# A change to a kernel

A Trainium2 kernel in raw Bass. Each change is traced through the code before it is run; then its result is given, and at the end why.

## The inputs

From the reference program:

~~~python
kernel_name = 'mk_conv_preact_d2_conv_nchw256_r2_909901'
_drawn_inputs = setup_inputs
def setup_inputs(seed: int=0):
    np.random.seed(seed)
    _w = jnp.asarray
    def _rec_inputs():
        import jax
        import jax.numpy as jnp
        _gk = jax.random.key(seed)
        x = -0.000125 + 0.9999 * jax.random.normal(jax.random.fold_in(_gk, 1), (2, 128, 128, 128), jnp.float32)
        return x
    x = _rec_inputs()
    def _L0_conv_setup():
        import jax, jax.numpy as jnp
        import numpy as np
        DIM = 128
        NUM_HEADS = 16
        WS = 8
        key = jax.random.key(seed)
        ks = jax.random.split(key, 6)
        B, C, H, W = (2, DIM, 128, 128)
        std = 1.0 / np.sqrt(C)
        x = jax.random.normal(ks[0], (B, C, H, W), dtype=jnp.float32)
        ac_w = jax.random.normal(ks[1], (C,), dtype=jnp.float32) * std
        ac_b = jax.random.normal(ks[2], (C,), dtype=jnp.float32) * 0.01
        qkv_w = jax.random.normal(ks[3], (3 * C, C), dtype=jnp.float32) * std
        proj_w = jax.random.normal(ks[4], (C, C), dtype=jnp.float32) * std
        proj_b = jax.random.normal(ks[5], (C,), dtype=jnp.float32) * 0.01
        return {'x': x, 'ac_w': ac_w, 'ac_b': ac_b, 'qkv_w': qkv_w, 'proj_w': proj_w, 'proj_b': proj_b}
    _L0_conv_all = _L0_conv_setup()
    _L0_conv_in = {k: v for k, v in _L0_conv_all.items() if k in ('ac_w', 'ac_b', 'qkv_w', 'proj_w', 'proj_b')}
    del _L0_conv_all
    def _L1_conv_setup():
        import jax, jax.numpy as jnp
        import numpy as np
        key = jax.random.key(seed)
        k1, k2, k3 = jax.random.split(key, 3)
        B, C, H, Wd = (16, 128, 56, 56)
        inp = jax.random.normal(k1, (B, C, H, Wd), dtype=jnp.float32)
        W = jax.random.normal(k2, (C, C, 3, 3), dtype=jnp.float32) / np.sqrt(C * 9)
        bias = jax.random.uniform(k3, (C, 1, 1), dtype=jnp.float32)
        return {'inp': inp, 'W': W, 'bias': bias}
    _L1_conv_all = _L1_conv_setup()
    _L1_conv_in = {k: v for k, v in _L1_conv_all.items() if k in ('W', 'bias')}
    del _L1_conv_all
    return {'x': x, 'L0_conv_ac_w': _L0_conv_in['ac_w'], 'L0_conv_ac_b': _L0_conv_in['ac_b'], 'L0_conv_qkv_w': _L0_conv_in['qkv_w'], 'L0_conv_proj_w': _L0_conv_in['proj_w'], 'L0_conv_proj_b': _L0_conv_in['proj_b'], 'L1_conv_W': _L1_conv_in['W'], 'L1_conv_bias': _L1_conv_in['bias']}
def setup_inputs(seed=0):
    import zlib
    import numpy as np
    out = dict(_drawn_inputs(seed))
    spreads = {}
    factors = {'L0_conv_ac_b': 40.345, 'L0_conv_proj_b': 5.661}
    for name, (base, spread) in spreads.items():
        noise = np.random.default_rng([zlib.crc32(name.encode()), seed]).standard_normal(out[name].shape)
        drawn = base * np.exp(spread * noise) if base else spread * noise
        out[name] = jnp.asarray(drawn.astype(out[name].dtype))
    for name, factor in factors.items():
        out[name] = (out[name] * factor).astype(out[name].dtype)
    return out
~~~

## The kernel

This version passes the check below. Parts that the changes do not touch are left out, as marked.

~~~python
from contextlib import ExitStack
import concourse.bass as bass
from concourse import mybir
F32 = mybir.dt.float32
F16 = mybir.dt.float16
ALU = mybir.AluOpType
ACT = mybir.ActivationFunctionType
AX = mybir.AxisListType
P = 128
BATCH = 2
C = 128
SIDE = 128
PIX = SIDE * SIDE
HEADS, HD, WS = 16, 8, 8
WIN = WS * WS
GROUPS, GC = 32, 4
EPS = 1e-5
UW = 8
UT = UW * WIN
UCOL = UW * WS
ACROSS = SIDE // UCOL
UNITS = PIX // UT
HR, HG, HJ = 2, 4, 2
PAIRS = UW // 2
EACH = UW // PAIRS
PARTS = 3
ROWS = HJ * HD * PARTS
HROWS = HD * PARTS
HP = HEADS // 2
VC = 4 * HD
HALF = 256
BUFS = 3
FIRST = 5
LAST = 3
G_MAX = 6.0
PAIR_MAX = 4096.0
QKV_SCALE = PAIR_MAX / (G_MAX * C)
CONV_SCALE = 256.0
TINY = 1e-12
CROWS = 8
CUNITS = SIDE // CROWS
XROWS = CROWS + 1
RING = 2 * CROWS + 2
OUTS = 3
WIDE = SIDE + 2
TAPS = 9
PLANES = 4
ROW_TAPS = 3
MATS = PLANES * ROW_TAPS
LOADS = 8
AHEAD = 8
def build(nc, x, ac_w, ac_b, qkv_w, proj_w, proj_b, conv_w, conv_b, out):
    stackd = nc.dram_tensor("stack_scratch", [BUFS, 2, P, PARTS, UT], F16, kind="Internal").ap()
    ctx = ExitStack()
    with ctx:
        def sb(name, shape, dt=F32):
            return ctx.enter_context(nc.sbuf_tensor(name, shape, dt))
# ... lines 58 to 64 left out
        w_hi = sb("w_hi", [P, 3, P], F16)
        w_lo = sb("w_lo", [P, 3, P], F16)
        pw = sb("pw", [P, P])
        c_hi = sb("c_hi", [P, MATS, P], F16)
        c_lo = sb("c_lo", [P, MATS, P], F16)
        adds = sb("adds", [P, HJ, VC])
        ident = sb("ident", [P, P])
        share = sb("share", [P, P])
        vecs = sb("vecs", [P, 4])
        st = sb("st", [P, UNITS, 6])
        sc = sb("sc", [P, 24])
        cf = sb("cf", [P, 12])
        am = sb("am", [P, 8])
        ws = sb("ws", [P, 8])
        m_all = sb("m_all", [P, 2, HEADS, PAIRS])
        m_pair = sb("m_pair", [PAIRS * HEADS, 2, P], F16)
        late_probs = sb("late_probs", [P, 2, 1024])
        work = sb("work", [P, 9984])
        def part(at, n):
            return work[:, at:at + n]
        aff = part(0, 512)
# ... lines 86 to 100 left out
        kept = [late_probs[:, e, :].rearrange("p (r c) -> p r c", r=CROWS) for e in range(2)]
        raw_qkv = part(0, 384).rearrange("p (t c) -> p t c", t=3)
        raw_proj = part(384, 128)
        raw_conv = part(640, C * TAPS).rearrange("p (i k) -> p i k", k=TAPS)
        mixed = part(1792, 2 * ROW_TAPS * C).rearrange("p (m k i) -> p m k i", m=2, k=ROW_TAPS)
        outer = part(2560, ROW_TAPS * C).rearrange("p (k i) -> p k i", k=ROW_TAPS)
        middle = part(2944, ROW_TAPS * C).rearrange("p (k i) -> p k i", k=ROW_TAPS)
        ones = work[0:2, 3328:3328 + P]
        ps = ctx.enter_context(nc.psum_tensor("ps", [P, 8, 512], F32))
        S_B, ST_B, PV_B, GA, GB = 0, 2, 4, 6, 7
        M_B = PV_B + 1
        NORM = 0
        names = {}
        def sem(name, per=1):
            s = ctx.enter_context(nc.semaphore(name))
            names[name] = (s, per)
            return s
# ... lines 118 to 139 left out
        pool_set = sem("pool_set"); pe_step = sem("pe_step"); act_step = sem("act_step")
        dve_step = sem("dve_step"); coef_ready = sem("coef_ready"); pads_zero = sem("pads_zero")
        aggr_done = sem("aggr_done"); gmean_done = sem("gmean_done"); dev_done = sem("dev_done")
        gvar_done = sem("gvar_done"); var_done = sem("var_done"); root_done = sem("root_done")
        amax_done = sem("amax_done"); diag_done = sem("diag_done"); scaled_done = sem("scaled_done")
        COUNTED = [n for n in names if n not in (
            "w_in kept_done pool_set pe_step act_step dve_step coef_ready pads_zero "
            "amax_done diag_done scaled_done aggr_done gmean_done dev_done gvar_done var_done root_done".split()) and not n.startswith("x_in")]
        def after(eng, s, unit, k=None):
            name = next(n for n, (h, _) in names.items() if h is s)
            per = names[name][1]
            eng.wait_ge(s, unit * per + (AHEAD * per + (per if k is None else k)))
        def pixels(u):
            return (u // ACROSS) * WS, (u % ACROSS) * UCOL
        block = ctx.enter_context(nc.Block())
        def iterations(b, one, late=None, at=0):
            for i in range(-FIRST, UNITS + LAST):
                if i == at and late:
                    late()
                one(i, i % BUFS, lambda lead: 0 <= i + lead < UNITS)
# ... lines 160 to 162 left out
        def carries(b, t):
            return b * (CUNITS // 2 - 1) + (t - 1) // 2
        def ring_rows(t):
            at = CROWS * (t % 2)
            return slice(at + (1 if t == 0 else 2), at + RING - CROWS)
        def new_rows(t):
            return slice(0 if t == 0 else 1, XROWS)
        def column(t, s):
            return cx[:, new_rows(t), s:s + SIDE - 1:2]
# ... lines 172 to 177 left out
        def v_columns(c, e, buf):
            return v_ext[64 * c:64 * c + 64, buf, e:UW:2, :, 0:HJ + 1:HJ, HD * c:HD * c + HD]
        A_SLOPE, A_OFF, A_MEAN, C_SLOPE, C_OFF, C_MINUS = 0, 1, 2, 3, 4, 5
        S_QKV, S_CONV, R_QKV, R_CONV, R_EXP, R_RES, R_MINUS = 0, 1, 2, 3, 4, 5, 6
        @block.sync
        def _(sp):
            sp.dma_start(raw_qkv, qkv_w.rearrange("(t d) c -> d t c", t=3)).then_inc(w_in, 16)
# ... lines 185 to 225 left out
                def one(i, m, live):
                    n = i + b * UNITS
                    if live(3):
                        queries_in(n + 3, (m + 3) % BUFS)
                        keys_in(n + 3, (m + 3) % BUFS)
                    if live(2):
                        maxima(n + 2, (m + 2) % BUFS)
                    if live(4):
                        after(sp, q_in, n + 1)
                        write(0, n + 4, (m + 4) % BUFS, q_lo_done, q_sent)
                        after(sp, k_in, n + 1)
                        write(1, n + 4, (m + 4) % BUFS, k_lo_done, k_sent)
# ... lines 238 to 241 left out
                def conv_one(t, top, bottom):
                    n = t + b * CUNITS
                    more = b + 1 < BATCH
                    if more and t == CUNITS - 4:
                        after(sp, cx_done, (b + 1) * CUNITS - 1)
                        sp.wait_ge(kept_done, 2)
                        for e in range(2):
                            refill(CUNITS - 2 + e, x_in[e])
                    after(sp, cadd_done, n)
                    after(sp, out_done, n - 1)
                    sp.dma_start(out[b, :, t * CROWS:t * CROWS + CROWS, :], c_out[n % OUTS][:, :, :]).then_inc(out_done, 16)
                    if more and t < CUNITS - 2:
                        after(sp, cx_done, n + 1)
                        after(sp, next_in, t - 1)
                        refill(t, next_in)
# ... lines 257 to 259 left out
        def _(pool):
# ... lines 261 to 273 left out
            g.affine_select(out=sv, in_=sv, compare_op=ALU.is_ge, fill=0.0,
                            base=0, pattern=[[-GC, GROUPS], [0, GC]], channel_multiplier=1).then_inc(pool_set, 1)
            pool.wait_ge(pool_set, 6)
            g.affine_select(out=sv, in_=sv, compare_op=ALU.is_ge, fill=0.0,
                            base=GC - 1, pattern=[[GC, GROUPS], [0, GC]], channel_multiplier=-1).then_inc(pool_set, 1)
            pool.wait_ge(pool_set, 7)
            g.memset(q_bd[:, :, :, :, :, :].bitcast(F32), 0.0).then_inc(pool_set, 1)
            pool.wait_ge(pool_set, 8)
            g.memset(k_pl[:, :, :, :], -PAIR_MAX).then_inc(pool_set, 1)
            pool.wait_ge(pool_set, 9)
            g.memset(v_ext[:, :, :, :, :, :], 0.0).then_inc(pool_set, 1)
            pool.wait_ge(pool_set, 10)
            g.memset(adds[:, :, :], 0.0).then_inc(pool_set, 1)
            pool.wait_ge(pool_set, 11)
# ... lines 288 to 299 left out
                def one(i, m, live):
                    n = i + b * UNITS
                    if live(-2):
                        quotient(n - 2, 1)
                    if live(3):
                        after(pool, g_hi_done, n + 3)
                        g.tensor_tensor(g_lo[:, (m + 3) % BUFS, :], g32, g_hi[:, (m + 3) % BUFS, :], ALU.subtract).then_inc(g_lo_done, 1)
                    if live(-3):
                        row, col = pixels(i - 3)
                        here = img[:, bass.ds(row, WS), bass.ds(col, UCOL)]
                        after(pool, res_done, n - 3)
                        g.tensor_tensor(here, here, res.rearrange("p (r c) -> p r c", r=WS), ALU.add).then_inc(x1_done, 1)
                    if live(-1):
                        quotient(n - 1, 0)
# ... lines 314 to 329 left out
                def conv_one(t, top, bottom):
                    n = t + b * CUNITS
                    more = b + 1 < BATCH
                    if more and top:
                        after(pool, x1_done, (b + 1) * UNITS - 1)
                        for e in range(2):
                            r0 = (CUNITS - 2 + e) * CROWS
                            g.tensor_copy(kept[e], img[:, r0:r0 + CROWS, :]).then_inc(kept_done, 1)
                        pool.wait_ge(kept_done, 2)
                    if not bottom or not more:
                        residual(t, n, more)
                conv_units(conv_one)
        @block.scalar
        def _(act):
            a = nc.scalar
            for n in COUNTED:
                s, per = names[n]
                act.sem_inc(s, AHEAD * per)
            def root(k):
                act.wait_ge(var_done, k + 1)
                a.activation(sc[:, 5:6], sc[:, 4:5], ACT.Sqrt).then_inc(root_done, 1)
            act.wait_ge(pe_step, 3)
            a.copy(w_hi[:, :, :], ps[:, 0, 0:3 * P].rearrange("p (t d) -> p t d", t=3)).then_inc(act_step, 1)
            act.wait_ge(pe_step, 4)
            a.copy(pw[:, :], ps[:, 1, 0:P]).then_inc(act_step, 1)
            for j in range(MATS // 4):
                act.wait_ge(pe_step, 5 + j)
                a.copy(c_hi[:, 4 * j:4 * j + 4, :], ps[:, 2 + j, :].rearrange("p (t d) -> p t d", d=P)).then_inc(act_step, 1)
            for b in range(BATCH):
                root(2 * b)
                act.preload_act_table_set("natural_log_exp_and_others")
                def exps(d, p):
                    h = p // 2
                    after(act, st_done, d, p + 1)
                    after(act, pv_done, d - 1, 2 * h + 2)
                    a.activation(probs[h][:, p % 2, :], ps[:, ST_B:ST_B + 2, :].rearrange("p w t -> p (w t)"), ACT.Exp,
                                 scale=ws[:, R_EXP:R_EXP + 1]).then_inc(exp_done, 1)
                def guesses(d, h):
                    after(act, pv_done, d, 2 * h + 2)
                    after(act, quot_out, d - 1, h + 1)
                    a.activation(guess[h], ps[:, PV_B + h, HALF:2 * HALF], ACT.Ln).then_inc(ln_done, 1)
                    after(act, ln_done, d, h + 1)
                    a.activation(guess[h], guess[h], ACT.Exp, scale=-1.0).then_inc(guess_done, 1)
                def one(i, m, live):
                    n = i + b * UNITS
                    if live(-1):
                        exps(n - 1, 3)
                    if live(4):
                        after(act, g32_done, n + 4)
                        after(act, v_done, n + 4 - BUFS)
                        a.copy(g_hi[:, (m + 4) % BUFS, :], g32).then_inc(g_hi_done, 1)
                    if live(-2):
                        after(act, proj_done, n - 2)
                        after(act, x1_done, n - 3)
                        a.activation(res.rearrange("p (y n x) -> p n y x", y=WS, n=UW),
                                     ps[:, GB, :].rearrange("p (n y x) -> p n y x", y=WS, n=UW), ACT.Identity,
                                     scale=ws[:, R_RES:R_RES + 1], bias=vecs[:, 2:3]).then_inc(res_done, 1)
                    if live(-1):
                        guesses(n - 1, 1)
                    if live(0):
                        exps(n, 0)
                    if live(2):
                        if b == 0 and i + 2 == 0:
                            act.wait_ge(pool_set, 10)
                        after(act, v_done, n + 2)
                        after(act, pv_done, n + 2 - BUFS)
                        for c, e in ((0, 0), (0, 1), (1, 0), (1, 1)):
                            a.copy(v_columns(c, e, (m + 2) % BUFS), v_heads(c, e)).then_inc(v_out, 1)
                    if live(0):
                        exps(n, 1)
                    if live(3):
                        after(act, k_done, n + 3)
                        after(act, k_sent, n + 2)
                        a.copy(qk[:, 2, :], ps[:, GB, :]).then_inc(k_hi_done, 1)
                    if live(1):
                        after(act, mt_done, n + 1)
                        after(act, m_in, n)
                        a.mul(m_pair[:, 0, :], ps[0:PAIRS * HEADS, M_B, 0:P], 1.0 / PAIR_MAX).then_inc(m_hi_done, 1)
                    if live(3):
                        after(act, q_done, n + 3)
                        after(act, q_sent, n + 2)
                        a.copy(qk[:, 1, :], ps[:, GA, :]).then_inc(q_hi_done, 1)
                    if live(0):
                        exps(n, 2)
                        guesses(n, 0)
                iterations(b, one, late=(lambda: bases(b * CUNITS - 1)) if b else None, at=-FIRST)
                root(2 * b + 1)
                def bases(n):
                    after(act, conv_done, n, 2)
                    after(act, out_done, n - OUTS)
                    for e, (col, bias) in enumerate(((R_CONV, vecs[:, 3:4]), (R_MINUS, cf[:, C_MINUS:C_MINUS + 1]))):
                        a.activation(outputs(c_out[n % OUTS], e), ps[:, PLANES * (n % 2) + 1, :], ACT.Identity,
                                     scale=ws[:, col:col + 1], bias=bias).then_inc(base_out, 1)
                def conv_one(t, top, bottom):
                    n = t + b * CUNITS
                    def normed(t, n):
                        after(act, planes_done, n - 1)
                        last = XROWS - (1 if t == CUNITS - 1 else 0)
                        r = slice(new_rows(t).start, last)
                        a.activation(cx[:, r, 1:1 + SIDE], img[:, t * CROWS + r.start:t * CROWS + r.stop, :],
                                     ACT.Identity, scale=cf[:, C_SLOPE:C_SLOPE + 1], bias=cf[:, C_OFF:C_OFF + 1]).then_inc(cx_done, 1)
                    def high(i, t, n):
                        after(act, planes_done, n, i + 1)
                        if t % 2 == 0:
                            after(act, conv_done, n - 1, i + 1)
                        elif t > 1:
                            after(act, carried, carries(b, t - 2))
                        a.copy(x_hi[:, i, ring_rows(t), :], plane[i][:, new_rows(t), :]).then_inc(x_hi_done, 1)
                    if top:
                        act.wait_ge(coef_ready, 2 * b + 2)
                        normed(t, n)
                        for i in range(PLANES):
                            high(i, t, n)
                        normed(t + 1, n + 1)
                    if not top:
                        bases(n - 1)
                    if not bottom:
                        for i in range(PLANES):
                            high(i, t + 1, n + 1)
                    if t + 2 < CUNITS:
                        normed(t + 2, n + 2)
                    if bottom and b + 1 == BATCH:
                        bases(n)
                conv_units(conv_one)
        @block.vector
        def _(dve):
            v = nc.vector
            chain = [0]
            def link(ins):
                chain[0] += 1
                ins.then_inc(dve_step, 1)
                dve.wait_ge(dve_step, chain[0])
# ... lines 462 to 475 left out
            link(v.tensor_tensor(ws[:, R_EXP:R_EXP + 1], ws[:, 5:6], ws[:, R_QKV:R_QKV + 1], ALU.mult))
            link(v.tensor_scalar(ws[:, R_RES:R_RES + 1], ws[:, R_QKV:R_QKV + 1], -1.0, None, ALU.mult))
            v.tensor_scalar(raw_qkv, raw_qkv, ws[:, S_QKV:S_QKV + 1], None, ALU.mult).then_inc(scaled_done, 1)
            link(v.tensor_scalar(ws[:, R_MINUS:R_MINUS + 1], ws[:, R_CONV:R_CONV + 1], -1.0, None, ALU.mult))
            link(v.tensor_scalar(raw_conv, raw_conv, ws[:, S_CONV:S_CONV + 1], None, ALU.mult))
            taps = [raw_conv[:, :, k:TAPS:3].rearrange("p i k -> p k i") for k in range(3)]
            link(v.tensor_scalar(middle, taps[1], 0.5, None, ALU.mult))
            link(v.tensor_tensor(outer, taps[0], taps[2], ALU.add))
            for e, op in enumerate((ALU.add, ALU.subtract)):
                link(v.scalar_tensor_tensor(out=mixed[:, e, :, :], in0=outer, scalar=0.5, in1=middle, op0=ALU.mult, op1=op))
            v.tensor_copy(am[:, 3:4], am[:, 0:1]).then_inc(scaled_done, 1)
            flat = img[:, :, :].rearrange("p r c -> p (r c)")
            for i in range(UNITS):
                if i % 4 == 0 and i <= 12:
                    if i == 0:
                        hi, lo, src = w_hi[:, :, :], w_lo[:, :, :], ps[:, 0, 0:3 * P]
                        dve.wait_ge(act_step, 1)
                    else:
                        j = i // 4 - 1
                        hi, lo, src = c_hi[:, 4 * j:4 * j + 4, :], c_lo[:, 4 * j:4 * j + 4, :], ps[:, 2 + j, :]
                        dve.wait_ge(act_step, 3 + j)
                    link(v.tensor_tensor(lo, src.rearrange("p (t d) -> p t d", d=P), hi, ALU.subtract))
                dve.wait_ge(x_in[i * LOADS // UNITS], 16)
                stats = v.bn_stats(st[:, i, :], flat[:, i * UT:(i + 1) * UT])
            link(stats)
            def norm(k):
                mean, var, gm, dev, gv, root, r, t0, t1 = (sc[:, j:j + 1] for j in (0, 1, 2, 3, 4, 5, 6, 7, 8))
                if k:
                    dve.wait_ge(root_done, k)
                v.bn_aggr(sc[:, 0:2], st[:, :, :].rearrange("p u s -> p (u s)")).then_inc(aggr_done, 1)
                dve.wait_ge(gmean_done, k + 1)
                link(v.tensor_copy(gm, ps[:, NORM, 0:1]))
                link(v.tensor_tensor(t0, mean, gm, ALU.subtract))
                link(v.tensor_tensor(t1, t0, t0, ALU.mult))
                v.tensor_tensor(dev, t1, var, ALU.add).then_inc(dev_done, 1)
                dve.wait_ge(gvar_done, k + 1)
                v.tensor_scalar(gv, ps[:, NORM, 1:2], EPS, None, ALU.add).then_inc(var_done, 1)
                dve.wait_ge(root_done, k + 1)
                link(v.reciprocal(r, root))
                link(v.tensor_tensor(t0, r, r, ALU.mult))
                link(v.tensor_tensor(t1, t0, gv, ALU.mult))
                link(v.tensor_scalar(t0, t1, -0.5, 1.5, ALU.mult, ALU.add))
                link(v.tensor_tensor(t1, r, t0, ALU.mult))
                link(v.tensor_copy(r, t1))
                return gm, r, t0, t1
            for b in range(BATCH):
                gm, r, t0, t1 = norm(2 * b)
                link(v.tensor_tensor(t0, r, vecs[:, 0:1], ALU.mult))
                link(v.tensor_tensor(t1, t0, gm, ALU.mult))
                link(v.tensor_tensor(sc[:, 9:10], vecs[:, 1:2], t1, ALU.subtract))
                link(v.tensor_tensor(cf[:, A_SLOPE:A_SLOPE + 1], t0, r, ALU.mult))
                link(v.tensor_tensor(cf[:, A_OFF:A_OFF + 1], sc[:, 9:10], r, ALU.mult))
                v.tensor_copy(cf[:, A_MEAN:A_MEAN + 1], gm).then_inc(coef_ready, 1)
                dve.wait_ge(coef_ready, 2 * b + 1)
                def scale(d, h):
                    after(dve, guess_done, d, h + 1)
                    after(dve, o_done, d - 1, h + 1)
                    v.tensor_tensor(quot[h].rearrange("p (s t) -> p s t", s=2), ps[:, PV_B + h, :].rearrange("p (s t) -> p s t", s=2),
                                    guess[h].unsqueeze(1).broadcast_to([P, 2, HALF]), ALU.mult).then_inc(quot_out, 1)
                def row_max(d, p):
                    after(dve, s_done, d, p + 1)
                    if p == 0:
                        after(dve, mt_done, d - 1)
                    v.tensor_reduce(m_all[:, 0, :, p],
                                    ps[:, S_B:S_B + 2, :].rearrange("p r (a k) -> p (r a) k", k=WIN), AX.X,
                                    ALU.max).then_inc(max_done, 1)
                def one(i, m, live):
                    n = i + b * UNITS
                    if live(5):
                        row, col = pixels(i + 5)
                        if b and i + 5 == 0:
                            after(dve, x_lo_done, b * CUNITS - 1)
                        after(dve, gpre_done, n + 4)
                        v.tensor_scalar(aff.rearrange("p (r c) -> p r c", r=WS), img[:, bass.ds(row, WS), bass.ds(col, UCOL)],
                                        cf[:, A_SLOPE:A_SLOPE + 1], cf[:, A_OFF:A_OFF + 1], ALU.mult, ALU.add).then_inc(aff_done, 1)
                    if live(1):
                        row_max(n + 1, 2)
                    if live(-1):
                        scale(n - 1, 1)
                    if live(1):
                        row_max(n + 1, 3)
                    if live(5):
                        row, col = pixels(i + 5)
                        after(dve, aff_done, n + 5)
                        after(dve, g32_done, n + 4)
                        v.scalar_tensor_tensor(out=gpre.rearrange("p (r c) -> p r c", r=WS),
                                               in0=img[:, bass.ds(row, WS), bass.ds(col, UCOL)],
                                               scalar=cf[:, A_MEAN:A_MEAN + 1],
                                               in1=aff.rearrange("p (r c) -> p r c", r=WS),
                                               op0=ALU.subtract, op1=ALU.mult).then_inc(gpre_done, 1)
                    if live(1):
                        after(dve, m_hi_done, n + 1)
                        v.scalar_tensor_tensor(out=m_pair[:, 1, :], in0=ps[0:PAIRS * HEADS, M_B, 0:P], scalar=1.0 / PAIR_MAX,
                                               in1=m_pair[:, 0, :], op0=ALU.mult, op1=ALU.subtract).then_inc(m_lo_done, 1)
                    if live(3):
                        after(dve, q_hi_done, n + 3)
                        v.tensor_tensor(qk[:, 0, :], ps[:, GA, :], qk[:, 1, :], ALU.subtract).then_inc(q_lo_done, 1)
                        after(dve, k_hi_done, n + 3)
                        v.tensor_tensor(qk[:, 3, :], ps[:, GB, :], qk[:, 2, :], ALU.subtract).then_inc(k_lo_done, 1)
                    if live(2):
                        row_max(n + 2, 0)
                    if live(-3):
                        row, col = pixels(i - 3)
                        after(dve, x1_done, n - 3)
                        v.bn_stats(st[:, i - 3, :],
                                   img[:, bass.ds(row, WS), bass.ds(col, UCOL)]).then_inc(bn_done, 1)
                    if live(5):
                        after(dve, gpre_done, n + 5)
                        after(dve, g_lo_done, n + 4)
                        v.tensor_scalar(g32.rearrange("p (n y x) -> p y n x", n=UW, y=WS),
                                        gpre.rearrange("p (y n x) -> p y n x", n=UW, y=WS),
                                        0.0, G_MAX, ALU.max, ALU.min).then_inc(g32_done, 1)
                    if live(0):
                        if b and i == 0:
                            after(dve, out_done, b * CUNITS - 1)
                        scale(n, 0)
                    if live(2):
                        row_max(n + 2, 1)
                iterations(b, one, late=(lambda: sums(b * CUNITS - 1)) if b else None, at=-FIRST)
                after(dve, bn_done, (b + 1) * UNITS - 1)
                gm, r, t0, t1 = norm(2 * b + 1)
                link(v.tensor_copy(cf[:, C_SLOPE:C_SLOPE + 1], r))
                link(v.tensor_tensor(t0, gm, r, ALU.mult))
                link(v.tensor_scalar(cf[:, C_MINUS:C_MINUS + 1], vecs[:, 3:4], -1.0, None, ALU.mult))
                v.tensor_scalar(cf[:, C_OFF:C_OFF + 1], t0, -1.0, None, ALU.mult).then_inc(coef_ready, 1)
                dve.wait_ge(coef_ready, 2 * b + 2)
                for side in (0, WIDE - 1):
                    v.memset(cx[:, :, side:side + 1], 0.0).then_inc(pads_zero, 1)
                v.memset(x_both[:, :, :, 0, :].rearrange("p k i c -> p (k i) c"), 0.0).then_inc(pads_zero, 1)
# ... lines 605 to 617 left out
                def sums(n):
                    ends(n)
                    middle_sums(n)
                def conv_one(t, top, bottom):
                    n = t + b * CUNITS
                    def plane_of(i, t, n):
                        after(dve, cx_done, n)
                        after(dve, x_lo_done, n - 1, i + 1)
                        if t == CUNITS - 1 and i == 0:
                            after(dve, planes_done, n - 1)
                            v.memset(cx[:, XROWS - 1, 1:1 + SIDE], 0.0).then_inc(pads_zero, 1)
                            dve.wait_ge(pads_zero, 4 * b + 4)
                        l, r, op = ((0, 2, ALU.subtract), (1, 2, ALU.add), (2, 1, ALU.subtract), (1, 3, ALU.subtract))[i]
                        v.tensor_tensor(plane[i][:, new_rows(t), :], column(t, l), column(t, r), op).then_inc(planes_done, 1)
                    def low(i, t, n):
                        after(dve, x_hi_done, n, i + 1)
                        v.tensor_tensor(x_lo[:, i, ring_rows(t), :], plane[i][:, new_rows(t), :], x_hi[:, i, ring_rows(t), :],
                                        ALU.subtract).then_inc(x_lo_done, 1)
# ... lines 636 to 640 left out
                        v.tensor_copy(flat[:, :, 0:2 * w], flat[:, :, (RING - 2) * w:RING * w]).then_inc(carried, 1)
                    more = b + 1 < BATCH
                    if top:
                        for i in range(PLANES):
                            plane_of(i, t, n)
                        for i in range(PLANES):
                            low(i, t, n)
                    if not bottom:
                        plane_of(0, t + 1, n + 1)
                        plane_of(1, t + 1, n + 1)
                    if not top:
# ... lines 652 to 684 left out
        def _(pe):
# ... lines 686 to 690 left out
            t_.matmul(ps[:, 0, 0:2], ones[:, :], am[0:2, 4:6], start=True, stop=True).then_inc(pe_step, 1)
            pe.wait_ge(scaled_done, 1)
            for k in range(3):
                mm = t_.transpose(ps[:, 0, k * P:(k + 1) * P], raw_qkv[:, k, :], ident[:, :])
            mm.then_inc(pe_step, 1)
            mm = t_.transpose(ps[:, 1, 0:P], raw_proj, ident[:, :])
            mm.then_inc(pe_step, 1)
            pe.wait_ge(scaled_done, 2)
            for q in range(MATS):
                i, k = divmod(q, ROW_TAPS)
                src = mixed[:, i - 1, k, :] if i in (1, 2) else raw_conv[:, :, 3 * k + (0 if i == 0 else 2)]
                mm = t_.transpose(ps[:, 2 + q // 4, (q % 4) * P:(q % 4 + 1) * P], src, ident[:, :])
                if q % 4 == 3:
                    mm.then_inc(pe_step, 1)
            def norm_mean(k):
                pe.wait_ge(aggr_done, k + 1)
                t_.matmul(ps[:, NORM, 0:1], share[:, :], sc[:, 0:1], start=True, stop=True).then_inc(gmean_done, 1)
            def norm_variance(k):
                pe.wait_ge(dev_done, k + 1)
                t_.matmul(ps[:, NORM, 1:2], share[:, :], sc[:, 3:4], start=True, stop=True).then_inc(gvar_done, 1)
            def three(o, lhs_hi, lhs_lo, rhs_hi, rhs_lo, first=True, last=True):
                t_.matmul(o, lhs_hi, rhs_hi, start=first, stop=False)
                t_.matmul(o, lhs_lo, rhs_hi, start=False, stop=False)
                return t_.matmul(o, lhs_hi, rhs_lo, start=False, stop=last)
            norm_mean(0)
            norm_variance(0)
            for b in range(BATCH):
                def project(which, bank, md, event):
# ... lines 719 to 728 left out
                def scores(d, md, p):
                    after(pe, max_done, d, p)
                    for g in range(HG):
                        for j in range(HJ):
                            for w in range(EACH):
                                tok = slice((EACH * p + w) * WIN, (EACH * p + w + 1) * WIN)
                                at = g * P + j * WIN
                                for r in range(HR):
                                    rows = slice(64 * r, 64 * r + ROWS)
                                    mm = t_.matmul(ps[64 * w:64 * w + 64, S_B + r, at:at + WIN],
                                                   q_bd[rows, md, r, g, j, tok], k_pl[rows, md, g, tok],
                                                   start=True, stop=True)
                    mm.then_inc(s_done, 1)
                def scores_t(d, md, p):
                    after(pe, exp_done, d, p)
                    for w in range(EACH):
                        tok = slice((EACH * p + w) * WIN, (EACH * p + w + 1) * WIN)
                        for g in range(HG):
                            a, c = g // 2, g % 2
                            mm = t_.matmul(ps[64 * c:64 * c + 64, ST_B + w, a * 256:a * 256 + 256],
                                           k_pl[:, md, g, tok], q_bd[:, md, :, g, :, tok],
                                           start=True, stop=True)
                    mm.then_inc(st_done, 1)
# ... lines 752 to 777 left out
                def one(i, m, live):
# ... lines 779 to 832 left out
                    if live(-1):
# ... lines 834 to 837 left out
                        after(pe, o_done, n - 1)
                        t_.matmul(ps[:, GB, :], pw[:, :], o_n, start=True, stop=True).then_inc(proj_done, 1)
                    if live(2):
                        scores(n + 2, (m + 2) % BUFS, 1)
                iterations(b, one)
                norm_mean(2 * b + 1)
                norm_variance(2 * b + 1)
                def conv_one(t, top, bottom):
# ... lines 846 to 863 left out
_INS = ["x", "L0_conv_ac_w", "L0_conv_ac_b", "L0_conv_qkv_w", "L0_conv_proj_w", "L0_conv_proj_b",
        "L1_conv_W", "L1_conv_bias"]
_OUT = ((2, 128, 128, 128), "float32")
def kernel(**inputs):
# ... lines 868 to 873 left out
    for name in _INS:
        a = _np.ascontiguousarray(inputs[name])
        arrays[f"in_{name}_dram"] = a
        args.append(nc.dram_tensor(f"in_{name}_dram", a.shape, _mybir.dt.from_np(a.dtype), kind="ExternalInput").ap())
    shape, dtype = _OUT
    args.append(nc.dram_tensor("out_0_dram", shape, _mybir.dt.from_np(_np.dtype(dtype)), kind="ExternalOutput").ap())
# ... lines 880 to 883 left out
~~~

## The check

Each version is built for the chip and then run in the instruction-level simulator with its race detector on. The run must end, and the outputs must be finite and agree with the reference within bounds. A version can fail by a data race, a semaphore race, a deadlock, NaN or inf, wrong values, a read of memory that it has not written, or a refusal by the build. The simulator fills memory that was never written with NaN and refuses most reads of bytes that still belong to an earlier tile.

## Change 1, to the kernel above

~~~diff
--- before.py
+++ after.py
@@ -49,6 +49,7 @@
 MATS = PLANES * ROW_TAPS
 LOADS = 8
 AHEAD = 8
+W_AT = -4
 def build(nc, x, ac_w, ac_b, qkv_w, proj_w, proj_b, conv_w, conv_b, out):
     stackd = nc.dram_tensor("stack_scratch", [BUFS, 2, P, PARTS, UT], F16, kind="Internal").ap()
     ctx = ExitStack()
@@ -75,7 +76,7 @@
         sc = sb("sc", [P, 24])
         cf = sb("cf", [P, 12])
         am = sb("am", [P, 8])
-        ws = sb("ws", [P, 8])
+        ws = sb("ws", [P, 9])
         m_all = sb("m_all", [P, 2, HEADS, PAIRS])
         m_pair = sb("m_pair", [PAIRS * HEADS, 2, P], F16)
         late_probs = sb("late_probs", [P, 2, 1024])
@@ -101,10 +102,11 @@
         kept = [late_probs[:, e, :].rearrange("p (r c) -> p r c", r=CROWS) for e in range(2)]
         raw_qkv = part(0, 384).rearrange("p (t c) -> p t c", t=3)
         raw_proj = part(384, 128)
-        raw_conv = part(640, C * TAPS).rearrange("p (i k) -> p i k", k=TAPS)
-        mixed = part(1792, 2 * ROW_TAPS * C).rearrange("p (m k i) -> p m k i", m=2, k=ROW_TAPS)
-        outer = part(2560, ROW_TAPS * C).rearrange("p (k i) -> p k i", k=ROW_TAPS)
-        middle = part(2944, ROW_TAPS * C).rearrange("p (k i) -> p k i", k=ROW_TAPS)
+        late_flat = late_probs[:, :, :].rearrange("p s t -> p (s t)")
+        raw_conv = late_flat[:, 0:C * TAPS].rearrange("p (i k) -> p i k", k=TAPS)
+        mixed = late_flat[:, C * TAPS:C * TAPS + 2 * ROW_TAPS * C].rearrange("p (m k i) -> p m k i", m=2, k=ROW_TAPS)
+        outer = part(6420, ROW_TAPS * C).rearrange("p (k i) -> p k i", k=ROW_TAPS)
+        middle = part(6804, ROW_TAPS * C).rearrange("p (k i) -> p k i", k=ROW_TAPS)
         ones = work[0:2, 3328:3328 + P]
         ps = ctx.enter_context(nc.psum_tensor("ps", [P, 8, 512], F32))
         S_B, ST_B, PV_B, GA, GB = 0, 2, 4, 6, 7
@@ -140,11 +142,11 @@
         pool_set = sem("pool_set"); pe_step = sem("pe_step"); act_step = sem("act_step")
         dve_step = sem("dve_step"); coef_ready = sem("coef_ready"); pads_zero = sem("pads_zero")
         aggr_done = sem("aggr_done"); gmean_done = sem("gmean_done"); dev_done = sem("dev_done")
-        gvar_done = sem("gvar_done"); var_done = sem("var_done"); root_done = sem("root_done")
-        amax_done = sem("amax_done"); diag_done = sem("diag_done"); scaled_done = sem("scaled_done")
+        gvar_done = sem("gvar_done"); root_done = sem("root_done")
+        amax_done = sem("amax_done"); diag_done = sem("diag_done"); scaled_done = sem("scaled_done"); mixed_done = sem("mixed_done"); weights_done = sem("weights_done")
         COUNTED = [n for n in names if n not in (
             "w_in kept_done pool_set pe_step act_step dve_step coef_ready pads_zero "
-            "amax_done diag_done scaled_done aggr_done gmean_done dev_done gvar_done var_done root_done".split()) and not n.startswith("x_in")]
+            "amax_done diag_done scaled_done aggr_done gmean_done dev_done gvar_done root_done weights_done mixed_done".split()) and not n.startswith("x_in")]
         def after(eng, s, unit, k=None):
             name = next(n for n, (h, _) in names.items() if h is s)
             per = names[name][1]
@@ -178,7 +180,7 @@
         def v_columns(c, e, buf):
             return v_ext[64 * c:64 * c + 64, buf, e:UW:2, :, 0:HJ + 1:HJ, HD * c:HD * c + HD]
         A_SLOPE, A_OFF, A_MEAN, C_SLOPE, C_OFF, C_MINUS = 0, 1, 2, 3, 4, 5
-        S_QKV, S_CONV, R_QKV, R_CONV, R_EXP, R_RES, R_MINUS = 0, 1, 2, 3, 4, 5, 6
+        S_QKV, S_CONV, R_QKV, R_CONV, R_EXP, R_RES, R_MINUS, R_EPS = 0, 1, 2, 3, 4, 5, 6, 8
         @block.sync
         def _(sp):
             sp.dma_start(raw_qkv, qkv_w.rearrange("(t d) c -> d t c", t=3)).then_inc(w_in, 16)
@@ -277,6 +279,7 @@
             g.affine_select(out=sv, in_=sv, compare_op=ALU.is_ge, fill=0.0,
                             base=GC - 1, pattern=[[GC, GROUPS], [0, GC]], channel_multiplier=-1).then_inc(pool_set, 1)
             pool.wait_ge(pool_set, 7)
+            pool.wait_ge(scaled_done, 1)
             g.memset(q_bd[:, :, :, :, :, :].bitcast(F32), 0.0).then_inc(pool_set, 1)
             pool.wait_ge(pool_set, 8)
             g.memset(k_pl[:, :, :, :], -PAIR_MAX).then_inc(pool_set, 1)
@@ -346,15 +349,12 @@
                 s, per = names[n]
                 act.sem_inc(s, AHEAD * per)
             def root(k):
-                act.wait_ge(var_done, k + 1)
-                a.activation(sc[:, 5:6], sc[:, 4:5], ACT.Sqrt).then_inc(root_done, 1)
+                act.wait_ge(gvar_done, k + 1)
+                a.activation(sc[:, 5:6], ps[:, NORM + 1, 0:1], ACT.Sqrt, bias=ws[:, R_EPS:R_EPS + 1]).then_inc(root_done, 1)
             act.wait_ge(pe_step, 3)
             a.copy(w_hi[:, :, :], ps[:, 0, 0:3 * P].rearrange("p (t d) -> p t d", t=3)).then_inc(act_step, 1)
             act.wait_ge(pe_step, 4)
             a.copy(pw[:, :], ps[:, 1, 0:P]).then_inc(act_step, 1)
-            for j in range(MATS // 4):
-                act.wait_ge(pe_step, 5 + j)
-                a.copy(c_hi[:, 4 * j:4 * j + 4, :], ps[:, 2 + j, :].rearrange("p (t d) -> p t d", d=P)).then_inc(act_step, 1)
             for b in range(BATCH):
                 root(2 * b)
                 act.preload_act_table_set("natural_log_exp_and_others")
@@ -370,6 +370,10 @@
                     a.activation(guess[h], ps[:, PV_B + h, HALF:2 * HALF], ACT.Ln).then_inc(ln_done, 1)
                     after(act, ln_done, d, h + 1)
                     a.activation(guess[h], guess[h], ACT.Exp, scale=-1.0).then_inc(guess_done, 1)
+                def strong_weights():
+                    for j in range(MATS // 4):
+                        act.wait_ge(pe_step, 5 + j)
+                        a.copy(c_hi[:, 4 * j:4 * j + 4, :], ps[:, 2 + j, :].rearrange("p (t d) -> p t d", d=P)).then_inc(act_step, 1)
                 def one(i, m, live):
                     n = i + b * UNITS
                     if live(-1):
@@ -412,7 +416,7 @@
                     if live(0):
                         exps(n, 2)
                         guesses(n, 0)
-                iterations(b, one, late=(lambda: bases(b * CUNITS - 1)) if b else None, at=-FIRST)
+                iterations(b, one, late=(lambda: bases(b * CUNITS - 1)) if b else strong_weights, at=-FIRST if b else W_AT + 2)
                 root(2 * b + 1)
                 def bases(n):
                     after(act, conv_done, n, 2)
@@ -436,7 +440,7 @@
                             after(act, carried, carries(b, t - 2))
                         a.copy(x_hi[:, i, ring_rows(t), :], plane[i][:, new_rows(t), :]).then_inc(x_hi_done, 1)
                     if top:
-                        act.wait_ge(coef_ready, 2 * b + 2)
+                        act.wait_ge(coef_ready, 4 * b + 4)
                         normed(t, n)
                         for i in range(PLANES):
                             high(i, t, n)
@@ -476,57 +480,55 @@
             link(v.tensor_tensor(ws[:, R_EXP:R_EXP + 1], ws[:, 5:6], ws[:, R_QKV:R_QKV + 1], ALU.mult))
             link(v.tensor_scalar(ws[:, R_RES:R_RES + 1], ws[:, R_QKV:R_QKV + 1], -1.0, None, ALU.mult))
             v.tensor_scalar(raw_qkv, raw_qkv, ws[:, S_QKV:S_QKV + 1], None, ALU.mult).then_inc(scaled_done, 1)
+            v.memset(ws[:, R_EPS:R_EPS + 1], EPS)
+            v.tensor_scalar(cf[:, C_MINUS:C_MINUS + 1], vecs[:, 3:4], -1.0, None, ALU.mult)
             link(v.tensor_scalar(ws[:, R_MINUS:R_MINUS + 1], ws[:, R_CONV:R_CONV + 1], -1.0, None, ALU.mult))
-            link(v.tensor_scalar(raw_conv, raw_conv, ws[:, S_CONV:S_CONV + 1], None, ALU.mult))
-            taps = [raw_conv[:, :, k:TAPS:3].rearrange("p i k -> p k i") for k in range(3)]
-            link(v.tensor_scalar(middle, taps[1], 0.5, None, ALU.mult))
-            link(v.tensor_tensor(outer, taps[0], taps[2], ALU.add))
-            for e, op in enumerate((ALU.add, ALU.subtract)):
-                link(v.scalar_tensor_tensor(out=mixed[:, e, :, :], in0=outer, scalar=0.5, in1=middle, op0=ALU.mult, op1=op))
-            v.tensor_copy(am[:, 3:4], am[:, 0:1]).then_inc(scaled_done, 1)
+            def weights():
+                taps = [raw_conv[:, :, k:TAPS:3].rearrange("p i k -> p k i") for k in range(3)]
+                link(v.tensor_scalar(raw_conv, raw_conv, ws[:, S_CONV:S_CONV + 1], None, ALU.mult))
+                v.tensor_scalar(middle, taps[1], 0.5, None, ALU.mult)
+                link(v.tensor_tensor(outer, taps[0], taps[2], ALU.add))
+                for e, op in enumerate((ALU.add, ALU.subtract)):
+                    v.scalar_tensor_tensor(out=mixed[:, e, :, :], in0=outer, scalar=0.5, in1=middle, op0=ALU.mult,
+                                           op1=op).then_inc(mixed_done, 1)
+            def weak_weights():
+                for j in range(MATS // 4):
+                    dve.wait_ge(act_step, 3 + j)
+                    v.tensor_tensor(c_lo[:, 4 * j:4 * j + 4, :], ps[:, 2 + j, :].rearrange("p (t d) -> p t d", d=P),
+                                    c_hi[:, 4 * j:4 * j + 4, :], ALU.subtract).then_inc(weights_done, 1)
             flat = img[:, :, :].rearrange("p r c -> p (r c)")
             for i in range(UNITS):
-                if i % 4 == 0 and i <= 12:
-                    if i == 0:
-                        hi, lo, src = w_hi[:, :, :], w_lo[:, :, :], ps[:, 0, 0:3 * P]
-                        dve.wait_ge(act_step, 1)
-                    else:
-                        j = i // 4 - 1
-                        hi, lo, src = c_hi[:, 4 * j:4 * j + 4, :], c_lo[:, 4 * j:4 * j + 4, :], ps[:, 2 + j, :]
-                        dve.wait_ge(act_step, 3 + j)
-                    link(v.tensor_tensor(lo, src.rearrange("p (t d) -> p t d", d=P), hi, ALU.subtract))
+                if i == 2:
+                    dve.wait_ge(act_step, 1)
+                    link(v.tensor_tensor(w_lo[:, :, :], ps[:, 0, 0:3 * P].rearrange("p (t d) -> p t d", d=P), w_hi[:, :, :], ALU.subtract))
                 dve.wait_ge(x_in[i * LOADS // UNITS], 16)
                 stats = v.bn_stats(st[:, i, :], flat[:, i * UT:(i + 1) * UT])
             link(stats)
-            def norm(k):
-                mean, var, gm, dev, gv, root, r, t0, t1 = (sc[:, j:j + 1] for j in (0, 1, 2, 3, 4, 5, 6, 7, 8))
+            def norm(k, slope):
+                mean, var, gm, dev, root, r, t0, t1 = (sc[:, j:j + 1] for j in (0, 1, 2, 3, 5, 6, 7, 8))
                 if k:
                     dve.wait_ge(root_done, k)
                 v.bn_aggr(sc[:, 0:2], st[:, :, :].rearrange("p u s -> p (u s)")).then_inc(aggr_done, 1)
                 dve.wait_ge(gmean_done, k + 1)
-                link(v.tensor_copy(gm, ps[:, NORM, 0:1]))
-                link(v.tensor_tensor(t0, mean, gm, ALU.subtract))
-                link(v.tensor_tensor(t1, t0, t0, ALU.mult))
-                v.tensor_tensor(dev, t1, var, ALU.add).then_inc(dev_done, 1)
-                dve.wait_ge(gvar_done, k + 1)
-                v.tensor_scalar(gv, ps[:, NORM, 1:2], EPS, None, ALU.add).then_inc(var_done, 1)
+                link(v.tensor_tensor(t0, mean, ps[:, NORM, 0:1], ALU.subtract))
+                v.scalar_tensor_tensor(out=dev, in0=t0, scalar=t0, in1=var, op0=ALU.mult, op1=ALU.add).then_inc(dev_done, 1)
+                v.tensor_copy(gm, ps[:, NORM, 0:1])
                 dve.wait_ge(root_done, k + 1)
                 link(v.reciprocal(r, root))
                 link(v.tensor_tensor(t0, r, r, ALU.mult))
-                link(v.tensor_tensor(t1, t0, gv, ALU.mult))
+                link(v.scalar_tensor_tensor(out=t1, in0=ps[:, NORM + 1, 0:1], scalar=EPS, in1=t0, op0=ALU.add, op1=ALU.mult))
                 link(v.tensor_scalar(t0, t1, -0.5, 1.5, ALU.mult, ALU.add))
-                link(v.tensor_tensor(t1, r, t0, ALU.mult))
-                link(v.tensor_copy(r, t1))
-                return gm, r, t0, t1
+                link(v.tensor_tensor(slope, r, t0, ALU.mult))
+                return gm, t0, t1
             for b in range(BATCH):
-                gm, r, t0, t1 = norm(2 * b)
+                r = sc[:, 9:10]
+                gm, t0, t1 = norm(2 * b, r)
                 link(v.tensor_tensor(t0, r, vecs[:, 0:1], ALU.mult))
-                link(v.tensor_tensor(t1, t0, gm, ALU.mult))
-                link(v.tensor_tensor(sc[:, 9:10], vecs[:, 1:2], t1, ALU.subtract))
-                link(v.tensor_tensor(cf[:, A_SLOPE:A_SLOPE + 1], t0, r, ALU.mult))
-                link(v.tensor_tensor(cf[:, A_OFF:A_OFF + 1], sc[:, 9:10], r, ALU.mult))
                 v.tensor_copy(cf[:, A_MEAN:A_MEAN + 1], gm).then_inc(coef_ready, 1)
-                dve.wait_ge(coef_ready, 2 * b + 1)
+                link(v.scalar_tensor_tensor(out=t1, in0=t0, scalar=gm, in1=vecs[:, 1:2], op0=ALU.mult, op1=ALU.subtract))
+                v.tensor_tensor(cf[:, A_SLOPE:A_SLOPE + 1], t0, r, ALU.mult).then_inc(coef_ready, 1)
+                v.tensor_scalar(cf[:, A_OFF:A_OFF + 1], t1, r, -1.0, ALU.mult, ALU.mult).then_inc(coef_ready, 1)
+                dve.wait_ge(coef_ready, 4 * b + 3)
                 def scale(d, h):
                     after(dve, guess_done, d, h + 1)
                     after(dve, o_done, d - 1, h + 1)
@@ -541,6 +543,8 @@
                                     ALU.max).then_inc(max_done, 1)
                 def one(i, m, live):
                     n = i + b * UNITS
+                    if b == 0 and i == W_AT + 3:
+                        weak_weights()
                     if live(5):
                         row, col = pixels(i + 5)
                         if b and i + 5 == 0:
@@ -591,14 +595,12 @@
                         scale(n, 0)
                     if live(2):
                         row_max(n + 2, 1)
-                iterations(b, one, late=(lambda: sums(b * CUNITS - 1)) if b else None, at=-FIRST)
+                iterations(b, one, late=(lambda: sums(b * CUNITS - 1)) if b else weights, at=-FIRST if b else W_AT)
                 after(dve, bn_done, (b + 1) * UNITS - 1)
-                gm, r, t0, t1 = norm(2 * b + 1)
-                link(v.tensor_copy(cf[:, C_SLOPE:C_SLOPE + 1], r))
-                link(v.tensor_tensor(t0, gm, r, ALU.mult))
-                link(v.tensor_scalar(cf[:, C_MINUS:C_MINUS + 1], vecs[:, 3:4], -1.0, None, ALU.mult))
-                v.tensor_scalar(cf[:, C_OFF:C_OFF + 1], t0, -1.0, None, ALU.mult).then_inc(coef_ready, 1)
-                dve.wait_ge(coef_ready, 2 * b + 2)
+                slope = cf[:, C_SLOPE:C_SLOPE + 1]
+                gm, t0, t1 = norm(2 * b + 1, slope)
+                v.tensor_scalar(cf[:, C_OFF:C_OFF + 1], gm, slope, -1.0, ALU.mult, ALU.mult).then_inc(coef_ready, 1)
+                dve.wait_ge(coef_ready, 4 * b + 4)
                 for side in (0, WIDE - 1):
                     v.memset(cx[:, :, side:side + 1], 0.0).then_inc(pads_zero, 1)
                 v.memset(x_both[:, :, :, 0, :].rearrange("p k i c -> p (k i) c"), 0.0).then_inc(pads_zero, 1)
@@ -641,10 +643,12 @@
                         v.tensor_copy(flat[:, :, 0:2 * w], flat[:, :, (RING - 2) * w:RING * w]).then_inc(carried, 1)
                     more = b + 1 < BATCH
                     if top:
-                        for i in range(PLANES):
-                            plane_of(i, t, n)
+                        plane_of(0, t, n)
+                        plane_of(1, t, n)
                         for i in range(PLANES):
                             low(i, t, n)
+                            if i < 2:
+                                plane_of(i + 2, t, n)
                     if not bottom:
                         plane_of(0, t + 1, n + 1)
                         plane_of(1, t + 1, n + 1)
@@ -695,23 +699,25 @@
             mm.then_inc(pe_step, 1)
             mm = t_.transpose(ps[:, 1, 0:P], raw_proj, ident[:, :])
             mm.then_inc(pe_step, 1)
-            pe.wait_ge(scaled_done, 2)
-            for q in range(MATS):
-                i, k = divmod(q, ROW_TAPS)
-                src = mixed[:, i - 1, k, :] if i in (1, 2) else raw_conv[:, :, 3 * k + (0 if i == 0 else 2)]
-                mm = t_.transpose(ps[:, 2 + q // 4, (q % 4) * P:(q % 4 + 1) * P], src, ident[:, :])
-                if q % 4 == 3:
-                    mm.then_inc(pe_step, 1)
+            def turned_weights():
+                pe.wait_ge(mixed_done, 2)
+                for q in range(MATS):
+                    i, k = divmod(q, ROW_TAPS)
+                    src = mixed[:, i - 1, k, :] if i in (1, 2) else raw_conv[:, :, 3 * k + (0 if i == 0 else 2)]
+                    mm = t_.transpose(ps[:, 2 + q // 4, (q % 4) * P:(q % 4 + 1) * P], src, ident[:, :])
+                    if q % 4 == 3:
+                        mm.then_inc(pe_step, 1)
             def norm_mean(k):
                 pe.wait_ge(aggr_done, k + 1)
                 t_.matmul(ps[:, NORM, 0:1], share[:, :], sc[:, 0:1], start=True, stop=True).then_inc(gmean_done, 1)
             def norm_variance(k):
                 pe.wait_ge(dev_done, k + 1)
-                t_.matmul(ps[:, NORM, 1:2], share[:, :], sc[:, 3:4], start=True, stop=True).then_inc(gvar_done, 1)
+                t_.matmul(ps[:, NORM + 1, 0:1], share[:, :], sc[:, 3:4], start=True, stop=True).then_inc(gvar_done, 1)
             def three(o, lhs_hi, lhs_lo, rhs_hi, rhs_lo, first=True, last=True):
                 t_.matmul(o, lhs_hi, rhs_hi, start=first, stop=False)
                 t_.matmul(o, lhs_lo, rhs_hi, start=False, stop=False)
                 return t_.matmul(o, lhs_hi, rhs_lo, start=False, stop=last)
+            pe.wait_ge(act_step, 2)
             norm_mean(0)
             norm_variance(0)
             for b in range(BATCH):
@@ -741,6 +747,8 @@
                     mm.then_inc(s_done, 1)
                 def scores_t(d, md, p):
                     after(pe, exp_done, d, p)
+                    if d == 0 and p == 0:
+                        pe.wait_ge(weights_done, MATS // 4)
                     for w in range(EACH):
                         tok = slice((EACH * p + w) * WIN, (EACH * p + w + 1) * WIN)
                         for g in range(HG):
@@ -839,7 +847,7 @@
                         t_.matmul(ps[:, GB, :], pw[:, :], o_n, start=True, stop=True).then_inc(proj_done, 1)
                     if live(2):
                         scores(n + 2, (m + 2) % BUFS, 1)
-                iterations(b, one)
+                iterations(b, one, late=None if b else turned_weights, at=W_AT + 2)
                 norm_mean(2 * b + 1)
                 norm_variance(2 * b + 1)
                 def conv_one(t, top, bottom):
~~~

### Trace

1. The hunks in order.
- `W_AT = -4`; `ws` grows to 9 columns.
- `raw_conv` and `mixed` move to `late_probs`; `outer` and `middle` move to `work` 6420..7188.
- `var_done` goes; `mixed_done` and `weights_done` arrive, uncounted. `R_EPS = 8`.
- Pool waits `scaled_done` 1 before its `q_bd` memset.
- ACT `root` reads `ps[:, NORM + 1, 0:1]` (bank 1) with a bias. The `c_hi` copies become `strong_weights` at i = -2. The `coef_ready` wait becomes 4b+4.
- DVE: `R_EPS` and `C_MINUS` are written early; `weights` runs at -4 and `weak_weights` at -1; `w_lo` moves to unit 2; `norm` is shortened; the planes of the top conv unit are interleaved with `low`.
- PE: `turned_weights` at -2 (banks 2, 3, 4), variance in bank 1, a wait on `act_step` 2, and a wait on `weights_done` in `scores_t`.

2. Sizes. `raw_conv` is 128·9 = 1152 columns and `mixed` is 768. Together they take 1920 of the 2048 columns of `late_probs`. Column 8 lies inside `ws`, and growth is 4 bytes per partition.

3. Do the counts meet? `mixed_done` gets one increment for each of two ops, and PE waits for 2. `act_step` is 1 and 2 for `w_hi` and `pw`, then 3, 4, 5; `weak_weights` waits `3 + j`. `pe_step` is 3 and 4, then 5, 6, 7, matching `5 + j`. `weights_done` reaches 3 = `MATS // 4`. The second `scaled_done` increment is gone, and so is its printed waiter. `AHEAD` is not added to the two new names, and plain `wait_ge` is used on them. `coef_ready` rises by 3 (A_MEAN, A_SLOPE, A_OFF) and then 1 (C_OFF): 3, 4, 7, 8. The waits are 4b+3 and 4b+4. All agree.

4. Can the delayed weights deadlock? DVE at -4 needs only its own earlier work for `weights`. PE at -2 waits on that. ACT at -2 waits on `pe_step` 5..7, which PE raises before its own `one(-2)`. DVE at -1 waits on `act_step` 5, which ACT raises before its `one(-2)`. `scores_t(0, …, 0)` waits on DVE's work at the top of -1. To get there DVE must finish -2, with `row_max(0,0)` and `row_max(0,1)`; these need `scores(0, …, 0)` and `scores(0, …, 1)`, and the latter is printed at the end of PE's `one(-2)`. The `scores_t` call is left out; `exps(0,0)` is in ACT trip 0. No printed cycle exists.

5. Can the Pool wait deadlock? `scaled_done` 1 needs DVE's scale chain. If that chain needed `pool_set` 8 or higher, it would cycle. The `identity` and `share` builds end by `pool_set` 7, before the new wait; what remains is filling of `q_bd`, `k_pl`, `v_ext` and `adds`, which weight scaling does not consume by name. The setup waits of DVE and PE are left out, so this closes only on what is printed.

6. Who else uses `late_probs`? `kept` aliases it, written by Pool only after `x1_done` of the batch's last unit. The `probs` definition is left out; if it includes `late_probs`, the first write is an `exps` on unit 0, behind `st_done`, hence behind `pe.wait_ge(weights_done, MATS // 4)`. DVE and PE have finished with `raw_conv` and `mixed` by then. Closed.

7. Who else uses 6420..7188 at trip -4? The layout is left out. By DVE's -4 the work in flight is unit 0's `aff`, `gpre`, `g32`. ACT's trip -3 begins with `after(act, g32_done, n + 4)` for unit 1, which DVE raises after `weights` in trip -4. So ACT's later writes, such as `qk`, follow the scratch use. Only an overlap with `gpre` or `g32` could hurt, and no printed line shows one. `aff` is 0..512, over `raw_qkv` and `raw_proj`. PE's reads of both end before `act_step` 2, and `pe.wait_ge(act_step, 2)` precedes `norm_mean(0)`, on which DVE waits.

8. Banks 2, 3, 4 at -2. The transposes fill bank 2, then 3, then 4; ACT reads a bank only after its `pe_step`, and DVE the same bank after `act_step`. The engines hold different banks. Next PE writers are `scores_t` in banks 2 and 3, guarded by `weights_done`, and PV in bank 4, behind exps of those scores. Scores use banks 0 and 1, the transposed maxima bank 5 (`M_B`). The V bank is left out (`v_heads`).

9. Variance in bank 1. For k = 0 the projection sits in bank 1 until ACT's `pw` copy; `act_step` 2 closes that. Bank 0 is read for `w_lo` by DVE before its `aggr_done`. While PE writes bank 1, DVE's unlinked `gm` copy reads bank 0: different banks, whereas one bank would collide as the Trainium skill's PSUM page states. ACT reads bank 1 after `gvar_done`, DVE after `root_done`. For k = 1 the earlier bank 1 reader is `row_max` on DVE, before `bn_aggr`.

10. For k = 2, is bank 1 still being read by ACT's `bases(14)` (4·0 + 1 = 1)? It runs in ACT's conv unit 15. DVE adds to the same `c_out` before `norm(2)`, presumably behind `base_out`, but `ends` and `middle_sums` are left out. The late `bases(15)` reads bank 5. No printed line breaks the order.

11. Same-engine hazards in `norm`. `t0` is linked before `dev` uses it as input and scalar. `gm` has several linked ops between its copy and its use. The Trainium skill's VectorE page says one intervening DVE op removes a stale read. `r`, `slope`, `t0` and `t1` are linked before use. `R_EPS` and `C_MINUS` precede a linked op on the FIFO engine, and ACT reaches them through `dev_done` → `gvar_done` or `coef_ready`. In `weights`, `middle` is unlinked, but the linked `outer` op stands between it and its reader.

12. Arithmetic. t1 = (var + EPS)·r², slope = r·(1.5 − 0.5·t1): the old step. `A_OFF` = (t0·gm − b)·r·(−1) = (b − t0·gm)·r, as before. `C_OFF` = −gm·slope, as before. `C_MINUS` is constant, so one write serves both batches; the load wait for `vecs` is left out. Each operation has at most one PSUM tensor input; pointer and immediate scalars are fp32.

13. Top-unit interleave. ACT's `high(0)` needs plane 0 and `high(1)` plane 1, both produced first. `low(0)` waits `x_hi_done` 1, then plane 2 is made; `low(1)` precedes plane 3. ACT never needs plane 3 for `high(1)`. No cycle, and the order of counts is kept.

14. No fault emerges. The riskiest new access is variance in bank 1 beside scores, projection and conv use; `pe.wait_ge(act_step, 2)` and the `root_done` wait close its first trip. Residual doubt lies in the left-out layout at 6420 and in the setup waits. The forecast is a pass.

Verdict before the run: it passes the check (chance of passing: 80 in 100).

### Result

The version passed the check. It also gave the right result on a Trainium2 chip.

## Why change 1 passed

A near version failed with a data race:

~~~text
PsumBankConflict: PSUM bank conflict (core 0): PE WRITE(ps) and the earlier Activation READ(ps) both use PSUM bank 1, partitions 0-31, and nothing orders them: the earlier instruction is Activation instruction #2 and engine PE is only synchronized with Activation instructions through #1.
Prior Instruction I-3008 : ACT TensorCopy wait:S[pe_step]>=4 out=[dt.float32@pw_set:[[128, 128], [1, 128]]] in=[dt.float32@ps_set+512:[[4096, 128], [1, 128]]]  update:S[act_step]++1
[cut]
~~~

From that version to this one:

~~~diff
--- before.py
+++ after.py
@@ -718,4 +718,5 @@
                 t_.matmul(o, lhs_lo, rhs_hi, start=False, stop=False)
                 return t_.matmul(o, lhs_hi, rhs_lo, start=False, stop=last)
+            pe.wait_ge(act_step, 2)
             norm_mean(0)
             norm_variance(0)
~~~

The easiest place to break was PSUM bank 1 at startup. The change moves the variance matmul to `ps[:, NORM + 1, 0:1]`, bank 1, which ACT instruction #2 reads into `pw` with `a.copy(pw[:, :], ps[:, 1, 0:P])`. It also takes the `c_hi` copies out of the startup, and with them DVE's waits `act_step` 3 to 5 in the statistics loop. What remains there is `dve.wait_ge(act_step, 1)`, which PE inherits through `aggr_done`.

Without `pe.wait_ge(act_step, 2)`, PE is therefore ordered only behind ACT instruction #1. That is what the message says of the PE write to bank 1 against the read `ps_set+512`, an offset of one bank, whose update is `act_step`. The added wait covers instruction #2 before `norm_mean(0)` and `norm_variance(0)`.

In the earlier kernel the variance went to bank 0, and DVE's wait for `act_step` 3 and above came before `aggr_done`, so the `pw` read was finished as well.

The deciding rule is on the Trainium skill's PSUM page: two engines must not touch one bank and quadrant together, and the hardware does not arbitrate. The message applies it to partitions 0-31. No chip run of the near version is shown; this version also gave the right result on one.

The trace in hindsight. The forecast was right. Step 9 decided it: "`act_step` 2 closes that" names the very line whose absence gave the bank 1 conflict, and step 14 repeats it as the riskiest access. Step 7 is too narrow in "Only an overlap with `gpre` or `g32` could hurt": ACT's `g_hi` copy and Pool's `g_lo` subtraction for unit 0 need no work of DVE's trip -4, so they can also run beside `weights`, and an overlap with either would hurt as well. The counts hold on recounting: `pe_step` 5 to 7, `act_step` 3 to 5, `weights_done` 3, `coef_ready` 3, 4, 7, 8.

Steps 5, 6, 7 and 10 rested in part on left-out lines: the setup waits, the `probs` definition, the layout at 6420 to 7188, and `ends` and `middle_sums`. The pass shows no deadlock from Pool's new wait and no detected race in the scratch or in bank 1 at the second batch; the lines that order them remain unprinted.

To carry over. When a PSUM result moves to another bank and waits are removed in the same change, list the last reader of the new bank on each engine and check that the writer's remaining waits, followed through other engines, reach that reader's completion and not only an earlier instruction's.
